# A change to a kernel

A Trainium2 kernel in raw Bass for eight cores. Each change is traced through the code before it is run; then its result is given, and at the end why.

## The inputs

From the reference program:

~~~python
kernel_name = 'mk_macaron_d1_jaxref_1024_4acb8f'
def setup_inputs(seed: int = 0):
    np.random.seed(seed)
    _w = jnp.asarray
    def _L0_attn_setup():
        import jax, jax.numpy as jnp
        import numpy as np
        N_HEADS = 16
        key = jax.random.key(seed)
        k1, k2 = jax.random.split(key)
        B, N, D = (2, 2048, 1024)
        hidden_states = jax.random.normal(k1, (B, N, D), dtype=jnp.float32)
        std = 0.02 / np.sqrt(2.0 * 24 * D)
        queries_weight = jax.random.normal(k2, (D, D), dtype=jnp.float32) * std
        return {'hidden_states': hidden_states, 'queries_weight': queries_weight}
    _L0_attn_in = _L0_attn_setup()
    def _L0_ffn_setup():
        import jax, jax.numpy as jnp
        import numpy as np
        B, N, D = (4, 2048, 1024)
        SPARSITY = 0.01
        key = jax.random.key(seed)
        k1, k2, k3 = jax.random.split(key, 3)
        x = jax.random.normal(k1, (B, N, D), dtype=jnp.float32)
        spatial = jax.random.normal(k2, (D, D), dtype=jnp.float32) * 0.02
        freq = jnp.fft.fft(spatial, axis=-1)
        k = int(D * SPARSITY)
        mag = jnp.abs(freq)
        kth = jax.lax.top_k(mag, k)[0][:, -1:]
        w_sparse = jnp.where(mag >= kth, freq, 0.0 + 0j)
        bias = jax.random.normal(k3, (D,), dtype=jnp.float32) * 0.01
        return {'x': x, 'w_freq_real': jnp.real(w_sparse).astype(jnp.float32), 'w_freq_imag': jnp.imag(w_sparse).astype(jnp.float32), 'bias': bias}
    _L0_ffn_in = _L0_ffn_setup()
    _d = {
        "L0_attn_hidden_states": _L0_attn_in["hidden_states"],
        "L0_attn_queries_weight": _L0_attn_in["queries_weight"],
        "L0_ffn_w_freq_real": _L0_ffn_in["w_freq_real"],
        "L0_ffn_w_freq_imag": _L0_ffn_in["w_freq_imag"],
        "L0_ffn_bias": _L0_ffn_in["bias"],
    }
    _x0 = _d["L0_attn_hidden_states"]
    _d["L0_attn_hidden_states"] = jax.random.normal(jax.random.fold_in(jax.random.key(seed), 1), (8, 4096, 1024), dtype=_x0.dtype)
    del _x0
    return _d
~~~

## The kernel

This version passes the check below. Parts that the changes do not touch are left out, as marked.

~~~python
import contextlib
import numpy as np
import concourse.bass as bass
import concourse.mybir as mybir
from concourse.bass_utils import run_bass_kernel_spmd
F32 = mybir.dt.float32
F16 = mybir.dt.float16
F32R = mybir.dt.float32r
BF16 = mybir.dt.bfloat16
AF = mybir.ActivationFunctionType
ALU = mybir.AluOpType
AX = mybir.AxisListType
D = 1024
T = 4096
NG = T // 128
NP = NG // 2
NH = 16
EPS = 1e-5
SPL = 128.0
SPH = 80.0
WS = 256.0
QK = 1.0 / 512.0
VS = 8.0
VA = (1.0 - 1.0 / (VS * VS)) ** 0.5
TINY = 1e-36
TS = 4096.0
NSLOT = 6
RING = [(1, 0), (1, 1)]
# ... lines 29 to 32 left out
RPOS = {item: i + 2 for i, item in enumerate(RING)}
BANKS = [0, 1, 4, 5, 2, 3, 6, 7]
GSLOT = {(0, 0): 0, (1, 0): 512, (1, 1): 1024, (0, 1): 1536}
def build_program():
    nc = bass.Bass("TRN2", target_bir_lowering=False)
    d_x = nc.dram_tensor("x", [T, D], F32, kind="ExternalInput")
    d_wq = nc.dram_tensor("wq", [D, D], F32, kind="ExternalInput")
    d_wra = nc.dram_tensor("wra", [512, D], F32, kind="ExternalInput")
    d_wrb = nc.dram_tensor("wrb", [512, D], F32, kind="ExternalInput")
    d_wia = nc.dram_tensor("wia", [512, D], F32, kind="ExternalInput")
    d_wib = nc.dram_tensor("wib", [512, D], F32, kind="ExternalInput")
    d_row0 = nc.dram_tensor("row0", [1, 2 * D], F32, kind="ExternalInput")
    d_bias = nc.dram_tensor("bias", [D], F32, kind="ExternalInput")
    d_tab = nc.dram_tensor("tab", [D, 1024], F16, kind="ExternalInput")
    d_mask = nc.dram_tensor("mask128", [128, 128], F32, kind="ExternalInput")
    d_id = nc.dram_tensor("ident", [128, 128], F32, kind="ExternalInput")
    d_out = nc.dram_tensor("out", [T, D], F32, kind="ExternalOutput")
    with contextlib.ExitStack() as S0:
        E0 = S0.enter_context
        with contextlib.ExitStack() as S2:
            ps_all = S2.enter_context(nc.psum_tensor("ps_all", [128, 4096], F32))
        ps_T = E0(nc.psum_tensor("ps_T", [128, 1024], F32))
        ps_A = [E0(nc.psum_tensor("ps_A0", [128, 1024], F32)),
                E0(nc.psum_tensor("ps_A1", [128, 1024], F32))]
        ps_S = E0(nc.psum_tensor("ps_S", [128, 512], F32))
        ps_B = E0(nc.psum_tensor("ps_B", [128, 512], F32))
        def sem(name):
            return E0(nc.semaphore(name))
# ... lines 61 to 98 left out
        m_mv = {k: sem("m_mv%d" % k) for k in (1, 2, 3)}
        m_ve = {k: sem("m_ve%d" % k) for k in (1, 2, 3)}
        m_rs = {k: sem("m_rs%d" % k) for k in (1, 2, 3)}
        m_n = {k: sem("m_n%d" % k) for k in (1, 2, 3)}
        m_b = {k: sem("m_b%d" % k) for k in (1, 3)}
        m_t = {k: sem("m_t%d" % k) for k in (1, 2, 3)}
        m_pu = {k: sem("m_pu%d" % k) for k in (1, 2, 3)}
# ... lines 106 to 125 left out
        s_ones = E0(nc.sbuf_tensor("s_ones", [128, 128], F32))
        smask = E0(nc.sbuf_tensor("smask", [128, 128], F32))
        sid = E0(nc.sbuf_tensor("sid", [128, 128], F32))
        gq = E0(nc.sbuf_tensor("gq", [128, 16], F32))
        sexp = E0(nc.sbuf_tensor("sexp", [128, 2], F32))
        snv = E0(nc.sbuf_tensor("snv", [128, 2], F32))
        scal = E0(nc.sbuf_tensor("scal", [128, 12], F32))
        bnst = {k: [E0(nc.sbuf_tensor("bnst%d%d" % (k, j), [128, 12], F32)) for j in range(2)]
                for k in (1, 2, 3)}
        mv = {k: [E0(nc.sbuf_tensor("mv%d%d" % (k, j), [128, 4], F32)) for j in range(2)]
              for k in (1, 2, 3)}
        rstd = {k: [E0(nc.sbuf_tensor("rstd%d%d" % (k, j), [128, 2], F32)) for j in range(2)]
                for k in (1, 2, 3)}
        with contextlib.ExitStack() as S1:
            E1 = S1.enter_context
            tst = E1(nc.sbuf_tensor("tst", [128, 8192], F16))
            fold = E1(nc.sbuf_tensor("fold", [128, 2048], F32))
            gf = E1(nc.sbuf_tensor("gf", [128, 2048], F32))
            tU = E1(nc.sbuf_tensor("tU", [128, 4096], F32R))
            tV = E1(nc.sbuf_tensor("tV", [128, 4096], F32R))
            gX = E1(nc.sbuf_tensor("gX", [128, 8192], F32R))
            gY = E1(nc.sbuf_tensor("gY", [128, 8192], F32R))
            with contextlib.ExitStack() as S4:
                row0 = S4.enter_context(nc.sbuf_tensor("row0_sb", [1, 2048], F32))
            uX = [E1(nc.sbuf_tensor("uX0", [128, 4096], F32R))]
            uY = [E1(nc.sbuf_tensor("uY0", [128, 4096], F32R))]
            with contextlib.ExitStack() as S4:
                E4 = S4.enter_context
                wst = [E4(nc.sbuf_tensor("wst0", [128, 4096], F32)),
                       E4(nc.sbuf_tensor("wst1", [128, 4096], F32))]
            uX.append(E1(nc.sbuf_tensor("uX1", [128, 4096], F32R)))
            uY.append(E1(nc.sbuf_tensor("uY1", [128, 4096], F32R)))
            junk = E1(nc.sbuf_tensor("junk", [128, 2048], F32))
        nA = [E0(nc.sbuf_tensor("nA%d" % j, [128, 1024], F32)) for j in range(2)]
        R = [E0(nc.sbuf_tensor("R%d" % j, [128, 1024], F32)) for j in range(2)]
        with contextlib.ExitStack() as S1:
            wqA = S1.enter_context(nc.sbuf_tensor("wqA", [128, 4096], F32))
        R += [E0(nc.sbuf_tensor("R%d" % j, [128, 1024], F32)) for j in range(2, NSLOT)]
        with contextlib.ExitStack() as S1:
            wqB = S1.enter_context(nc.sbuf_tensor("wqB", [128, 4096], F32))
        qU = E0(nc.sbuf_tensor("qU", [128, 2048], F16))
        qV = E0(nc.sbuf_tensor("qV", [128, 2048], F16))
        E0(nc.sbuf_tensor("pad5", [128, 1024], F32))
        qX = E0(nc.sbuf_tensor("qX", [128, 2048], F16))
        qY = E0(nc.sbuf_tensor("qY", [128, 2048], F16))
        sX = [E0(nc.sbuf_tensor("sX%d" % j, [128, 2048], F16)) for j in range(2)]
        sY = [E0(nc.sbuf_tensor("sY0", [128, 2048], F16))]
        with contextlib.ExitStack() as S1:
            vc = S1.enter_context(nc.sbuf_tensor("vc", [128, 1024], F32))
        sY.append(E0(nc.sbuf_tensor("sY1", [128, 2048], F16)))
        wMX = E0(nc.sbuf_tensor("wMX", [128, 8192], F16))
        with contextlib.ExitStack() as S1:
            vt = S1.enter_context(nc.sbuf_tensor("vt", [128, 2048], F32))
        vU = [E0(nc.sbuf_tensor("vU%d" % j, [128, 1024], F16)) for j in range(2)]
        vV = [E0(nc.sbuf_tensor("vV%d" % j, [128, 1024], F16)) for j in range(2)]
        sU = [E0(nc.sbuf_tensor("sU0", [128, 1024], F16))]
        sV = [E0(nc.sbuf_tensor("sV0", [128, 1024], F16))]
        wMY = E0(nc.sbuf_tensor("wMY", [128, 8192], F16))
        with contextlib.ExitStack() as S1:
            mst = [S1.enter_context(nc.sbuf_tensor("mst%d" % j, [128, 2048], F32))
                   for j in range(2)]
        sM = [E0(nc.sbuf_tensor("sM%d" % j, [128, 1024], F32)) for j in range(2)]
        n2 = [E0(nc.sbuf_tensor("n2%d" % j, [128, 1024], F32)) for j in range(2)]
        wQX = E0(nc.sbuf_tensor("wQX", [128, 8192], F16))
        sU.append(E0(nc.sbuf_tensor("sU1", [128, 1024], F16)))
        sV.append(E0(nc.sbuf_tensor("sV1", [128, 1024], F16)))
        E0(nc.sbuf_tensor("pad2", [128, 3072], F32))
        wQY = E0(nc.sbuf_tensor("wQY", [128, 8192], F16))
        pU = [E0(nc.sbuf_tensor("pU%d" % j, [128, 1024], F16)) for j in range(2)]
        E0(nc.sbuf_tensor("pad3", [128, 1024], F32))
        pV = [E0(nc.sbuf_tensor("pV%d" % j, [128, 1024], F16)) for j in range(2)]
        E0(nc.sbuf_tensor("pad4", [128, 1024], F32))
        pU.append(E0(nc.sbuf_tensor("pU2", [128, 1024], F16)))
        pV.append(E0(nc.sbuf_tensor("pV2", [128, 1024], F16)))
        sqj = E0(nc.sbuf_tensor("sqj", [128, 1024], F32))
        sbias = E0(nc.sbuf_tensor("sbias", [128, 1024], F32))
        block = E0(nc.Block())
        def tile128(buf, ob, j):
            return buf[:, 1024 * ob + 128 * j:1024 * ob + 128 * (j + 1)]
        def qbank(P, half):
            return 1 - half if P == NP - 1 else half
        def bank(i):
            return ps_all[:, 512 * i:512 * (i + 1)]
        def wqsrc(j):
            return (wqB if j < 4 else wqA)[:, 1024 * (j % 4):1024 * (j % 4 + 1)]
        def sc_(m, i):
            return scal[:, 6 * m + i:6 * m + i + 1]
        def sy_load(sy, g):
            sy.dma_start(R[g % NSLOT][:, :], d_x[128 * g:128 * (g + 1), :]
                         ).then_inc(m_dx[g % NSLOT], 16)
        @block.sync
        def _(sy):
            for t in range(4):
                if t >= 2:
                    sy.wait_ge(m_fold, 2 * (t - 1))
                for n, src_ in enumerate((d_wra, d_wrb, d_wia, d_wib)):
                    sy.dma_start(wst[t % 2][:, 1024 * n:1024 * (n + 1)],
                                 src_[128 * t:128 * (t + 1), :]
                                 ).then_inc((m_dwr if n < 2 else m_dwi)[t % 2], 16)
                if t == 0:
                    sy.dma_start(row0[:, :], d_row0.ap()).then_inc(m_drow, 16)
                sy.dma_start(tst[:, 2048 * t:2048 * (t + 1)].rearrange("p (n a) -> p n a", a=1024),
                             d_tab[256 * t:256 * (t + 1), :].rearrange("(n p) a -> p n a", p=128)
                             ).then_inc(m_dtab[t], 16)
            sy.dma_start(smask[:, :], d_mask.ap()).then_inc(m_dsm, 16)
            sy.dma_start(sid[:, :], d_id.ap()).then_inc(m_dsm, 16)
            sy.dma_start(sbias[:, :], d_bias.ap().unsqueeze(0).broadcast_to([128, D])
                         ).then_inc(m_dbias, 16)
            sy.wait_ge(m_tu, 4)
            sy.wait_ge(m_tv, 4)
            for g in range(2):
                sy_load(sy, g)
            sy.wait_ge(m_gx, 8)
            sy.wait_ge(m_gy, 8)
            sy.wait_ge(m_gq, 4)
            for h in range(2):
                for j in range(4):
                    if h:
                        sy.wait_ge(m_qq, j + 1)
                    r0 = 512 * h + 128 * j
                    sy.dma_start(wqA[:, 1024 * j:1024 * (j + 1)], d_wq[r0:r0 + 128, :]
                                 ).then_inc(m_dq[h], 16)
            sy.wait_ge(m_v, 4)
            for j in range(4):
                sy.dma_start(wqB[:, 1024 * j:1024 * (j + 1)], d_wq[128 * j:128 * (j + 1), :]
                             ).then_inc(m_dq[2], 16)
            sy.wait_ge(m_qx, 4)
            sy.wait_ge(m_qy, 4)
            for g in range(2, NSLOT):
                sy_load(sy, g)
            for g in range(NG - 1):
                sy.wait_ge(m_e[3], g + 1)
                sy.dma_start(d_out[128 * g:128 * (g + 1), :], R[g % NSLOT][:, :]
                             ).then_inc(m_do[g % NSLOT], 16)
                if g + NSLOT < NG:
                    sy.wait_ge(m_do[g % NSLOT], 16 * (g // NSLOT + 1))
                    sy_load(sy, g + NSLOT)
            for h in range(2):
                sy.wait_ge(m_eh, h + 1)
                sy.dma_start(d_out[128 * (NG - 1):T, 512 * h:512 * (h + 1)],
                             R[(NG - 1) % NSLOT][:, 512 * h:512 * (h + 1)]
                             ).then_inc(m_doh, 16)
            for s in range(NSLOT):
                sy.wait_ge(m_do[s], 16 * len(range(s, NG - 1, NSLOT)))
            sy.wait_ge(m_doh, 32)
            sy.wait_ge(m_dsm, 32)
            sy.wait_ge(m_dbias, 16)
        def gp_scales(gp, m, undo):
# ... lines 274 to 280 left out
            gp.tensor_scalar(sc_(m, 2), sc_(m, 0), WS * (SPH - 1.0), None,
                             op0=ALU.mult).then_inc(m_sc[m], 1)
            gp.tensor_scalar(sc_(m, 3), sc_(m, 0), WS * SPH, None,
                             op0=ALU.mult).then_inc(m_sc[m], 1)
            gp.tensor_scalar(sc_(m, 4), sc_(m, 1), undo / WS, None,
                             op0=ALU.mult).then_inc(m_sc[m], 1)
        def gp_rstd(gp, k, g):
            gp.wait_ge(m_mv[k], g + 1)
            if g >= 2:
                gp.wait_ge(m_n[k], g - 1)
            r2 = rstd[k][g % 2]
            if k == 1:
                gp.tensor_scalar(r2[:, 0:1], mv[k][g % 2][:, 1:2], EPS, None,
                                 op0=ALU.add).then_inc(m_ve[k], 1)
            else:
                vs2 = VS * VS if k == 2 else 1.0
                gp.tensor_scalar(r2[:, 0:1], mv[k][g % 2][:, 3:4], 1.0 / D / vs2, EPS / vs2,
                                 op0=ALU.mult, op1=ALU.add).then_inc(m_ve[k], 1)
            gp.wait_ge(m_ve[k], g + 1)
            gp.tensor_tensor(r2[:, 1:2], r2[:, 0:1], sexp[:, 0:1], op=ALU.pow).then_inc(m_rs[k], 1)
        def gp_bias(gp, k, g):
            r = R[g % NSLOT]
            gp.wait_ge(m_n[k], g + 1)
            gp.tensor_tensor(r[:, :], r[:, :], sbias[:, :], op=ALU.add).then_inc(m_b[k], 1)
        @block.gpsimd
        def _(gp):
            gp.memset(s_ones[:, :], 1.0).then_inc(m_ones, 1)
            gp.memset(sexp[:, 0:1], -0.5).then_inc(m_exp, 1)
            gp.memset(sexp[:, 1:2], 0.5).then_inc(m_exp, 1)
            gp.wait_ge(m_exp, 2)
            gp_rstd(gp, 1, 0)
            gp_rstd(gp, 1, 1)
            gp_scales(gp, 0, 0.5)
            gp.wait_ge(m_bh, 1)
            gp.wait_ge(m_my, 2)
            gp_bias(gp, 1, 0)
            gp.wait_ge(m_my, 4)
            gp_bias(gp, 1, 1)
            gp_scales(gp, 1, 1.0 / QK)
            gp.wait_ge(m_v, 4)
            for j in range(2):
                gp.memset(sU[j][:, :], 0.0).then_inc(m_sz, 1)
                gp.memset(sV[j][:, :], 0.0).then_inc(m_sz, 1)
            gp_rstd(gp, 2, 0)
            for P in range(NP):
                a, b, a1, b1, a2, b2 = [2 * P - 2 + i for i in range(6)]
                gp_rstd(gp, 2, b1)
                if P < NP - 1:
                    gp_rstd(gp, 1, a2)
                if P:
                    gp.wait_ge(m_n[2], b1 + 1)
                    gp_bias(gp, 3, b)
                if P < NP - 1:
                    gp_rstd(gp, 1, b2)
                    gp.wait_ge(m_n[1], b2 + 1)
                    gp_bias(gp, 1, a2)
                    gp_bias(gp, 1, b2)
                gp_rstd(gp, 3, a1)
                if P < NP - 1:
                    gp_rstd(gp, 2, a2)
                    gp.wait_ge(m_n[2], a2 + 1)
                gp_bias(gp, 3, a1)
                gp_rstd(gp, 3, b1)
            gp_bias(gp, 3, NG - 1)
        def pe_transpose(pe, k, g, src):
            pe.wait_ge(m_n[k], g + 1)
            for i in range(8):
                last = pe.matmul(ps_T[:, 128 * i:128 * (i + 1)], src[:, 128 * i:128 * (i + 1)],
                                 sid[:, :], is_transpose=True,
                                 start=(i % 4 == 0), stop=(i % 4 == 3))
            last.then_inc(m_t[k], 1)
        def pe_t_read(pe, k, g):
            pe.wait_ge(m_pu[k], g + 1)
            pe.wait_ge(m_pv[k], g + 1)
        def pe_ffn(pe, k, g, a, parts):
            i = RPOS[k, g] % 3
            for part in parts:
                if part == 0:
                    pe.wait_ge(m_pu[k], g + 1)
                if part == 4:
                    pe.wait_ge(m_pv[k], g + 1)
                plane, w = ((pU[i], wMX), (pV[i], wMY))[part // 4]
                for kb in range(2 * (part % 4), 2 * (part % 4) + 2):
                    for h in range(2):
                        last = pe.matmul(ps_A[a][:, 512 * h:512 * (h + 1)],
                                         plane[:, 128 * kb:128 * (kb + 1)],
                                         w[:, 1024 * kb + 512 * h:1024 * kb + 512 * (h + 1)],
                                         start=(part == 0 and kb == 0),
                                         stop=(part == 7 and kb == 7))
                if part == 7:
                    last.then_inc(m_f[k], 1)
        def pe_ffn_halves(pe, g, a):
            i = RPOS[3, g] % 3
            pe.wait_ge(m_pu[3], g + 1)
            for h in range(2):
                for n, (plane, w) in enumerate(((pU[i], wMX), (pV[i], wMY))):
                    if n == 1 and h == 0:
                        pe.wait_ge(m_pv[3], g + 1)
                    for kb in range(8):
                        last = pe.matmul(ps_A[a][:, 512 * h:512 * (h + 1)],
                                         plane[:, 128 * kb:128 * (kb + 1)],
                                         w[:, 1024 * kb + 512 * h:1024 * kb + 512 * (h + 1)],
                                         start=(n == 0 and kb == 0), stop=(n == 1 and kb == 7))
                last.then_inc(m_fh, 1)
        def pe_first(pe, g, blocks, opens, closes):
            i = RPOS[1, g] % 3
            if opens:
                pe.wait_ge(m_pu[1], g + 1)
            for n, (plane, w) in enumerate(((pU[i], wMX), (pV[i], wMY))):
                if opens and n:
# ... lines 391 to 400 left out
        def pe_query(pe, P, blocks):
            for ob in blocks:
                slot = ps_A[qbank(P, ob // 4)][:, 256 * (ob % 4):256 * (ob % 4 + 1)]
                for kb in range(8):
                    pe.matmul(slot, tile128(wQX, kb, ob), qU[:, 256 * kb:256 * (kb + 1)],
                              start=(kb == 0), stop=False)
                if P == 0 and ob == 0:
                    pe.wait_ge(m_pv[2], 2)
                    pe.wait_ge(m_qy, 8)
                for kb in range(8):
                    last = pe.matmul(slot, tile128(wQY, kb, ob), qV[:, 256 * kb:256 * (kb + 1)],
                                     start=False, stop=(kb == 7))
                if ob % 2:
                    last.then_inc(m_q, 1)
        def pe_score(pe, g, w):
            P, j = g // 2, g % 2
            dst = ps_T
            pe.wait_ge(m_px, 4 * P + 2 * w + 2)
            pe.wait_ge(m_py, 4 * P + 2 * w + 2)
            for p in range(4 * w, 4 * w + 4):
                t0 = 256 * p + 128 * j
                for n, (kk, qq) in enumerate(((qU, qX), (qV, qY))):
                    for half in range(2):
                        c0 = 512 * half + 128 * (p % 4)
                        rows = slice(64 * half, 64 * half + 64)
                        last = pe.matmul(dst[:, c0:c0 + 128], kk[rows, t0:t0 + 128],
                                         qq[rows, t0:t0 + 128],
                                         start=(p % 4 == 0 and n == 0), stop=(p % 4 == 3 and n == 1),
                                         tile_position=(64 * half, 0), skip_group_check=True)
            last.then_inc(m_s, 1)
# ... lines 431 to 474 left out
        def _(pe):
# ... lines 476 to 496 left out
            for at in range(4):
# ... lines 498 to 507 left out
                for i, (n, x, y) in enumerate(order):
                    if at == 2 and i == 2:
                        pe_t_read(pe, 1, 0)
                    if at == 3 and i == 3:
                        pe.wait_ge(m_vt, 6)
                        pe.wait_ge(m_qq, 8)
                        pe.matmul(ps_A[0][:, 0:8], s_ones[:, :], gq[:, 8:16], start=True,
                                  stop=True).then_inc(m_nm, 1)
                    if at == 0 and i < 2:
                        pe.wait_ge(m_ux, 8 + BANKS.index(n) + 1)
                        pe.wait_ge(m_uy, 8 + BANKS.index(n) + 1)
                    if at == 0 and i == 2:
# ... lines 520 to 523 left out
                        pe.matmul(ps_all[:, 3584:3588], s_ones[:, :], gq[:, 0:4], start=True,
                                  stop=True).then_inc(m_nm, 1)
                    b = bank(4 * (at % 2) + n)
                    for r in range(4 * y, 4 * y + 4):
# ... lines 528 to 549 left out
            for P in range(NP - 1):
# ... lines 551 to 563 left out
                    pe_ffn(pe, 3, b, 1, range(4))
                if P:
                    pe_t_read(pe, 2, b1)
                    pe_transpose(pe, 1, a2, nA[0])
                    pe_ffn(pe, 3, b, 1, range(4, 8))
                    pe.wait_ge(m_e[3], a + 1)
                else:
                    pe.wait_ge(m_pu[2], 2)
                    pe.wait_ge(m_qx, 8)
                    pe.wait_ge(m_e[1], 1)
                pe_query(pe, P, (0, 1))
                if P:
                    pe_t_read(pe, 1, a2)
                    pe_transpose(pe, 1, b2, nA[1])
                else:
                    pe_transpose(pe, 1, a2, nA[0])
                pe_query(pe, P, (2, 3))
                if P:
                    pe.wait_ge(m_e[3], b + 1)
                else:
                    pe_t_read(pe, 1, a2)
                    pe_transpose(pe, 1, b2, nA[1])
                    pe.wait_ge(m_e[1], b1 + 1)
                pe_query(pe, P, (4,))
                pe_t_read(pe, 1, b2)
                pe_score(pe, a1, 0)
                pe_query(pe, P, (5, 6))
                pe.wait_ge(m_ma, 4 * P + 1)
# ... lines 592 to 616 left out
            P = NP - 1
# ... lines 618 to 657 left out
            pe_ffn(pe, 3, a1, 0, range(4, 8))
            pe.wait_ge(m_e[3], NG - 2)
            pe_ffn_halves(pe, b1, 1)
        def sc_round(se, k, g):
            se.wait_ge(m_t[k], g + 1)
            if k == 2:
                t3 = ps_T[:, :].rearrange("p (f q) -> p f q", q=128)
                u3 = qU[:, :].rearrange("p (f q) -> p f q", q=256)
                q0 = 128 * (g % 2)
                if g >= 2:
                    se.wait_ge(m_q, 4 * (g // 2))
                    se.wait_ge(m_s, 4 * (g // 2))
                else:
                    se.wait_ge(m_qy, 6)
                se.activation(u3[:, :, q0:q0 + 128], t3, AF.Copy,
                              scale=1.0 / SPH).then_inc(m_pu[2], 1)
                if g >= 2:
                    se.wait_ge(m_o, 2 * (g - 1))
                se.activation(vU[g % 2][:, :], n2[g % 2][:, :], AF.Copy,
                              scale=VA / VS).then_inc(m_vu, 1)
                return
            i = RPOS[k, g]
            if i >= 5:
                kk, gg = RING[i - 5]
                se.wait_ge(m_f[kk], gg + 1)
            se.activation(pU[i % 3][:, :], ps_T[:, :], AF.Copy,
                          scale=1.0 / SPH).then_inc(m_pu[k], 1)
        def sc_query(se, P, b):
            se.wait_ge(m_q, 4 * P + b + 1)
            if P:
                se.wait_ge(m_o, 4 * P)
            se.activation(qX[:, 512 * b:512 * (b + 1)],
                          ps_A[qbank(P, b // 2)][:, 512 * (b % 2):512 * (b % 2 + 1)], AF.Copy,
                          scale=QK / VS * (SPH - 1.0)).then_inc(m_px, 1)
        def sc_score(se, g, w):
            n = 4 * (g // 2) + 2 * w + g % 2
            se.wait_ge(m_ma, n + 1)
            if g >= 2:
                se.wait_ge(m_o, 2 * (g - 1))
            se.activation(sX[g % 2][:, 1024 * w:1024 * (w + 1)], sM[n % 2][:, :], AF.Copy,
                          scale=VA / VS).then_inc(m_ax, 1)
        def sc_state(se, g):
            se.wait_ge(m_st, g + 1)
            if g:
                se.wait_ge(m_o, 2 * g)
            else:
                se.wait_ge(m_sz, 4)
            s4 = sU[(g + 1) % 2][:, :].rearrange("p (f h c) -> p f h c", h=2, c=64)
            for half in range(2):
                rows = slice(64 * half, 64 * half + 64)
                se.activation(s4[rows, :, half, :],
                              ps_S[rows, :].rearrange("p (f c) -> p f c", c=64),
                              AF.Copy, scale=1.0 / SPH).then_inc(m_su, 1)
        def sc_var(se, k, g):
            m = mv[k][g % 2]
            if g >= 2:
                se.wait_ge(m_n[k], g - 1)
            if k == 2:
                se.wait_ge(m_e[1], g + 1)
                se.activation(m[:, 2:3], m[:, 0:1], AF.Copy, scale=-1.0 / D).then_inc(m_mu[2], 1)
            else:
                se.wait_ge(m_e[2], 2 * g + 2)
# ... lines 720 to 722 left out
            se.activation(sqj[:, :], R[g % NSLOT][:, :], AF.Square, bias=m[:, 2:3],
                          accum_out=m[:, 3:4]).then_inc(m_mv[k], 1)
        def sc_table(se, t, plane):
            r0 = 4 * (t // 2) + t % 2
            dst, done = ((tU, m_tu), (tV, m_tv))[plane]
            se.wait_ge(m_dtab[t], 16)
            se.activation(dst[:, :].rearrange("p (r a) -> p r a", a=512)[:, r0:r0 + 3:2, :],
                          tst[:, 2048 * t:2048 * (t + 1)].rearrange(
                              "p (n a) -> p n a", a=1024)[:, :, 512 * plane:512 * (plane + 1)],
                          AF.Copy, scale=1.0 / TS).then_inc(done, 1)
        def sc_spec(se, t):
            for n, (sem_g, count) in enumerate(((m_gc, 2 * t + 2), (m_gs, 2 * t + 3))):
                se.wait_ge(sem_g, count)
                se.activation(gX[:, 2048 * t + 1024 * n:2048 * t + 1024 * (n + 1)],
                              gf[:, 1024 * n:1024 * (n + 1)], AF.Copy,
                              scale=SPL - 1.0).then_inc(m_gx, 1)
        def sc_specsum(se, t):
            if t:
                se.wait_ge(m_gq, t)
            se.activation(junk[:, :], gf[:, :], AF.Square,
                          accum_out=gq[:, t:t + 1]).then_inc(m_gq, 1)
        def sc_u(se, x, steps):
            for i in steps:
                b = BANKS[i]
                se.wait_ge(m_u, 8 * x + i + 1)
                if x:
                    se.wait_ge(m_fold, 8)
                else:
                    se.wait_ge(m_gs, 3)
                se.activation(uX[x][:, 512 * b:512 * (b + 1)], bank(b), AF.Copy,
                              scale=SPL - 1.0).then_inc(m_ux, 1)
        def sc_qsum(se, j):
            if j:
                se.wait_ge(m_qq, j)
            se.activation(junk[:, 1024:2048], wqA[:, 1024 * (j % 4):1024 * (j % 4 + 1)], AF.Square,
                          accum_out=gq[:, 8 + j:9 + j]).then_inc(m_qq, 1)
        @block.scalar
        def _(se):
# ... lines 761 to 811 left out
            for i, j in enumerate((4, 5, 6, 7, 0, 1, 2, 3)):
                if j == 0:
                    se.wait_ge(m_dq[2], 64)
                se.activation(wQX[:, 1024 * j:1024 * (j + 1)], wqsrc(j),
                              AF.Copy, scale=sc_(1, 2)).then_inc(m_qx, 1)
                if i == 5:
                    sc_var(se, 2, 0)
# ... lines 819 to 850 left out
        def ve_stats(ve, g):
            r, st = R[g % NSLOT], bnst[1][g % 2]
            ve.wait_ge(m_dx[g % NSLOT], 16 * (g // NSLOT + 1))
            for h in range(2):
                ve.bn_stats(st[:, 6 * h:6 * h + 6], r[:, 512 * h:512 * (h + 1)]
                            ).then_inc(m_bn[1], 1)
            ve.wait_ge(m_bn[1], 2 * g + 2)
            ve.bn_aggr(mv[1][g % 2][:, 0:2], st[:, :].rearrange("p (c s) -> p c s", s=6)
                       ).then_inc(m_mv[1], 1)
        def ve_norm(ve, k, g, dst):
            ve.wait_ge(m_mv[k], g + 1)
            ve.wait_ge(m_rs[k], g + 1)
            m = mv[k][g % 2]
            if k == 1:
                ve.tensor_scalar(dst[:, :], R[g % NSLOT][:, :], m[:, 0:1],
                                 rstd[k][g % 2][:, 1:2], op0=ALU.subtract,
                                 op1=ALU.mult).then_inc(m_n[k], 1)
            else:
                ve.tensor_scalar(dst[:, :], R[g % NSLOT][:, :], m[:, 2:3],
                                 rstd[k][g % 2][:, 1:2], op0=ALU.add,
                                 op1=ALU.mult).then_inc(m_n[k], 1)
        def ve_rest(ve, k, g):
            ve.wait_ge(m_pu[k], g + 1)
            if k == 2:
                q0 = 128 * (g % 2)
                t3 = ps_T[:, :].rearrange("p (f q) -> p f q", q=128)
                u3 = qU[:, :].rearrange("p (f q) -> p f q", q=256)
                v3 = qV[:, :].rearrange("p (f q) -> p f q", q=256)
                ve.scalar_tensor_tensor(v3[:, :, q0:q0 + 128],
                                        u3[:, :, q0:q0 + 128], 1.0 - SPH, t3,
                                        op0=ALU.mult, op1=ALU.add).then_inc(m_pv[2], 1)
                return
            i = RPOS[k, g] % 3
            ve.scalar_tensor_tensor(pV[i][:, :], pU[i][:, :], 1.0 - SPH,
                                    ps_T[:, :], op0=ALU.mult,
                                    op1=ALU.add).then_inc(m_pv[k], 1)
        def ve_value(ve, g):
            ve.wait_ge(m_vu, g + 1)
            if g >= 2:
                ve.wait_ge(m_o, 2 * (g - 1))
            ve.scalar_tensor_tensor(vV[g % 2][:, :], vU[g % 2][:, :], -VS * VA,
                                    n2[g % 2][:, :], op0=ALU.mult,
                                    op1=ALU.add).then_inc(m_vv, 1)
        def ve_ffn(ve, k, g, a):
            r = R[g % NSLOT]
            ve.wait_ge(m_b[k], g + 1)
            ve.wait_ge(m_f[k], g + 1)
            if k == 1:
                if g >= 2:
                    ve.wait_ge(m_mu[2], g - 1)
                ve.scalar_tensor_tensor(r[:, :], ps_A[a][:, :], sc_(0, 4), r[:, :], op0=ALU.mult,
                                        op1=ALU.add, accum_out=mv[2][g % 2][:, 0:1]
                                        ).then_inc(m_e[1], 1)
            else:
                ve.scalar_tensor_tensor(r[:, :], ps_A[a][:, :], sc_(0, 4), r[:, :], op0=ALU.mult,
                                        op1=ALU.add).then_inc(m_e[3], 1)
        def ve_query(ve, P, b):
            ve.wait_ge(m_px, 4 * P + b + 1)
            ve.scalar_tensor_tensor(qY[:, 512 * b:512 * (b + 1)],
                                    ps_A[qbank(P, b // 2)][:, 512 * (b % 2):512 * (b % 2 + 1)],
                                    QK / VS * SPH,
                                    qX[:, 512 * b:512 * (b + 1)], op0=ALU.mult,
                                    op1=ALU.subtract).then_inc(m_py, 1)
        def ve_mask(ve, g, w):
            src = ps_T
            n = 4 * (g // 2) + 2 * w + g % 2
            ve.wait_ge(m_s, n + 1)
            if n >= 2:
                ve.wait_ge(m_ax, n - 1)
                ve.wait_ge(m_ay, n - 1)
            ve.tensor_tensor(sM[n % 2][:, :].rearrange("p (h q) -> p h q", q=128),
                             src[:, :].rearrange("p (h q) -> p h q", q=128),
                             smask[:, :].unsqueeze(1).broadcast_to([128, 8, 128]),
                             op=ALU.mult).then_inc(m_ma, 1)
        def ve_score(ve, g, w):
            n = 4 * (g // 2) + 2 * w + g % 2
            ve.wait_ge(m_ma, n + 1)
            ve.wait_ge(m_ax, n + 1)
            ve.scalar_tensor_tensor(sY[g % 2][:, 1024 * w:1024 * (w + 1)],
                                    sX[g % 2][:, 1024 * w:1024 * (w + 1)], -VS * VA,
                                    sM[n % 2][:, :], op0=ALU.mult,
                                    op1=ALU.add).then_inc(m_ay, 1)
        def ve_state(ve, g):
            u4 = sU[(g + 1) % 2][:, :].rearrange("p (f h c) -> p f h c", h=2, c=64)
            v4 = sV[(g + 1) % 2][:, :].rearrange("p (f h c) -> p f h c", h=2, c=64)
            for half in range(2):
                rows = slice(64 * half, 64 * half + 64)
                ve.wait_ge(m_su, 2 * g + half + 1)
                ve.scalar_tensor_tensor(v4[rows, :, half, :], u4[rows, :, half, :], 1.0 - SPH,
                                        ps_S[rows, :].rearrange("p (f c) -> p f c", c=64),
                                        op0=ALU.mult, op1=ALU.add).then_inc(m_sv, 1)
        def ve_att(ve, g, w):
            r = R[g % NSLOT][:, 512 * w:512 * (w + 1)]
            ve.wait_ge(m_o, 2 * g + w + 1)
            if g >= 2:
                ve.wait_ge(m_mu[3], g - 1)
            ve.scalar_tensor_tensor(r, ps_B[:, :], sc_(1, 4), r, op0=ALU.mult,
                                    op1=ALU.add, accum_out=mv[3][g % 2][:, w:w + 1]
                                    ).then_inc(m_e[2], 1)
        def ve_wq(ve, i):
            j = (4, 5, 6, 7, 0, 1, 2, 3)[i]
            ve.wait_ge(m_dq[2] if j < 4 else m_dq[1], 64)
            ve.wait_ge(m_qx, i + 1)
            ve.scalar_tensor_tensor(wQY[:, 1024 * j:1024 * (j + 1)], wqsrc(j), sc_(1, 3),
                                    wQX[:, 1024 * j:1024 * (j + 1)],
                                    op0=ALU.mult, op1=ALU.subtract).then_inc(m_qy, 1)
        def ve_pairs(ve, t):
            w = wst[t % 2]
            f3 = fold[:, :].rearrange("p (h m c) -> p h m c", h=2, m=2)
            a3 = w[:, :].rearrange("p (n h c) -> p n h c", n=4, h=2)
            if t:
                ve.wait_ge(m_gs, 2 * t + 1)
            ve.wait_ge(m_dwr[t % 2], 32 * (t // 2 + 1))
            ve.tensor_tensor(f3[:, :, 0, :], a3[:, 0, :, :], a3[:, 1, :, :],
                             op=ALU.add).then_inc(m_fold, 1)
            ve.wait_ge(m_dwi[t % 2], 32 * (t // 2 + 1))
            ve.tensor_tensor(f3[:, :, 1, :], a3[:, 2, :, :], a3[:, 3, :, :],
                             op=ALU.subtract).then_inc(m_fold, 1)
# ... lines 969 to 988 left out
        def ve_grest(ve, t):
            for n in range(2):
                g0 = 2048 * t + 1024 * n
                ve.wait_ge(m_gx, 2 * t + n + 1)
                ve.scalar_tensor_tensor(gY[:, g0:g0 + 1024], gf[:, 1024 * n:1024 * (n + 1)], SPL,
                                        gX[:, g0:g0 + 1024].bitcast(F32),
                                        op0=ALU.mult, op1=ALU.subtract).then_inc(m_gy, 1)
        def ve_urest(ve, x, steps):
            for i in steps:
                b = BANKS[i]
                ve.wait_ge(m_ux, 8 * x + i + 1)
                ve.scalar_tensor_tensor(uY[x][:, 512 * b:512 * (b + 1)], bank(b), SPL,
                                        uX[x][:, 512 * b:512 * (b + 1)].bitcast(F32),
                                        op0=ALU.mult, op1=ALU.subtract).then_inc(m_uy, 1)
        @block.vector
        def _(ve):
# ... lines 1005 to 1026 left out
            for at in range(4):
# ... lines 1028 to 1047 left out
                ve.tensor_tensor(m2[:, 1024:2048], vt[:, 0:1024], vt[:, 1024:2048],
                                 op=ALU.subtract).then_inc(m_mf, 1)
                if at == 2:
                    ve.wait_ge(m_nm, 2)
                    ve.tensor_reduce(snv[:, 1:2], ps_A[0][:, 0:8], axis=AX.X,
                                     op=ALU.add).then_inc(m_nv, 1)
                for n in range(2):
# ... lines 1055 to 1058 left out
                    ve.scalar_tensor_tensor(wMY[:, 1024 * ab:1024 * (ab + 1)],
                                            m2[:, 1024 * n:1024 * (n + 1)], sc_(0, 3),
                                            wMX[:, 1024 * ab:1024 * (ab + 1)],
                                            op0=ALU.mult, op1=ALU.subtract).then_inc(m_my, 1)
            ve.wait_ge(m_dsm, 32)
            ve.wait_ge(m_sc[1], 6)
# ... lines 1065 to 1068 left out
            for P in range(NP):
                a, b, a1, b1, a2, b2 = [2 * P - 2 + i for i in range(6)]
                more = P < NP - 1
                if P:
# ... lines 1073 to 1075 left out
                    if more:
                        ve_stats(ve, a2)
                    ve.wait_ge(m_t[2], b + 1)
                    ve_norm(ve, 2, b1, n2[1])
                else:
# ... lines 1081 to 1094 left out
                        ve_rest(ve, 2, b1)
                    ve_ffn(ve, 3, a, 0)
                if more:
                    if P:
                        ve.wait_ge(m_t[3], a + 1)
                    else:
                        ve.wait_ge(m_t[1], 1)
                    ve_norm(ve, 1, a2, nA[0])
                if P and more:
                    ve_rest(ve, 2, b1)
                ve_value(ve, b1)
                if more:
                    ve_stats(ve, b2)
                    ve_rest(ve, 1, a2)
                    if P:
                        ve.wait_ge(m_t[3], b + 1)
                    else:
                        ve.wait_ge(m_t[1], 2)
                    ve_norm(ve, 1, b2, nA[1])
                    if P:
                        ve_ffn(ve, 3, b, 1)
                ve_query(ve, P, 0)
                if more:
                    ve_rest(ve, 1, b2)
# ... lines 1119 to 1132 left out
                if more:
                    ve_ffn(ve, 1, a2, 0)
                    ve_att(ve, b1, 0)
                    ve.wait_ge(m_t[1], a2 + 1)
                    ve_norm(ve, 3, a1, nA[0])
                    ve_state(ve, b1)
                    ve.wait_ge(m_t[2], a1 + 1)
                    ve_norm(ve, 2, a2, n2[0])
                    ve_att(ve, b1, 1)
                    ve_rest(ve, 3, a1)
                    ve.wait_ge(m_t[1], b2 + 1)
                    ve_norm(ve, 3, b1, nA[1])
                else:
                    ve_att(ve, b1, 0)
# ... lines 1147 to 1152 left out
            ve_ffn(ve, 3, NG - 2, 0)
            ve.wait_ge(m_b[3], NG)
            for h in range(2):
                r = R[(NG - 1) % NSLOT][:, 512 * h:512 * (h + 1)]
                ve.wait_ge(m_fh, h + 1)
                ve.scalar_tensor_tensor(r, ps_A[1][:, 512 * h:512 * (h + 1)], sc_(0, 4), r,
                                        op0=ALU.mult, op1=ALU.add).then_inc(m_eh, 1)
    return nc
_DFT_CACHE = {}
# ... lines 1162 to 1179 left out
def kernel(L0_attn_hidden_states, L0_attn_queries_weight,
# ... lines 1181 to 1198 left out
    shared = {
        "wq": wq, "bias": bias, "tab": cc["tab"], "mask128": cc["mask"], "ident": cc["ident"],
        "wra": np.ascontiguousarray(wra), "wrb": np.ascontiguousarray(wrb),
        "wia": np.ascontiguousarray(wia), "wib": np.ascontiguousarray(wib),
        "row0": np.ascontiguousarray(row0),
    }
    in_maps = []
    for b in range(8):
        in_maps.append({"x": np.ascontiguousarray(x[b]), **shared})
    res = run_bass_kernel_spmd(nc, in_maps, core_ids=list(range(8)))
    out = np.empty((8, T, D), dtype=np.float32)
    for b in range(8):
# ... lines 1211 to 1213 left out
~~~

## The check

Each version is built for the chip and then run in the instruction-level simulator with its race detector on. The run must end, and the outputs must be finite and agree with the reference within bounds. A version can fail by a data race, a semaphore race, a deadlock, NaN or inf, wrong values, a read of memory that it has not written, or a refusal by the build. The simulator fills memory that was never written with NaN and refuses most reads of bytes that still belong to an earlier tile. The race detector takes semaphore waits and drains, with what follows from them, as order. Queue order serves between TensorE's matmuls and transposes, except in the row-tile case below; on another engine it does not order a compute instruction's write after an earlier compute instruction's read, whatever the distance. It also counts as data races, when nothing orders them, two engines on one PSUM bank and 32-partition quadrant, reads included; two matmuls from different row tiles of one tiling mode into one bank and quadrant; and two Pool instructions in which different Q7 cores both read or both write the same 16 partitions, the cores being counted from each operand's start partition. A wait on an engine's compute instruction covers its earlier compute instructions. Most reads of SBUF or PSUM bytes last written under another tensor's name are refused, padding included.

## Change 1, to the kernel above

~~~diff
--- before.py
+++ after.py
@@ -36,6 +36,7 @@
 def build_program():
     nc = bass.Bass("TRN2", target_bir_lowering=False)
     d_x = nc.dram_tensor("x", [T, D], F32, kind="ExternalInput")
+    d_xt = nc.dram_tensor("xt", [T, D], F32, kind="ExternalInput")
     d_wq = nc.dram_tensor("wq", [D, D], F32, kind="ExternalInput")
     d_wra = nc.dram_tensor("wra", [512, D], F32, kind="ExternalInput")
     d_wrb = nc.dram_tensor("wrb", [512, D], F32, kind="ExternalInput")
@@ -99,6 +100,10 @@
         m_mv = {k: sem("m_mv%d" % k) for k in (1, 2, 3)}
         m_ve = {k: sem("m_ve%d" % k) for k in (1, 2, 3)}
         m_rs = {k: sem("m_rs%d" % k) for k in (1, 2, 3)}
+        m_dt = [sem("m_dt%d" % i) for i in range(2)]
+        m_dg = sem("m_dg")
+        m_rb = sem("m_rb")
+        m_xr = sem("m_xr")
         m_n = {k: sem("m_n%d" % k) for k in (1, 2, 3)}
         m_b = {k: sem("m_b%d" % k) for k in (1, 3)}
         m_t = {k: sem("m_t%d" % k) for k in (1, 2, 3)}
@@ -136,6 +141,7 @@
               for k in (1, 2, 3)}
         rstd = {k: [E0(nc.sbuf_tensor("rstd%d%d" % (k, j), [128, 2], F32)) for j in range(2)]
                 for k in (1, 2, 3)}
+        dg = E0(nc.sbuf_tensor("dg", [128, 256], F32))
         with contextlib.ExitStack() as S1:
             E1 = S1.enter_context
             tst = E1(nc.sbuf_tensor("tst", [128, 8192], F16))
@@ -189,7 +195,8 @@
         wQX = E0(nc.sbuf_tensor("wQX", [128, 8192], F16))
         sU.append(E0(nc.sbuf_tensor("sU1", [128, 1024], F16)))
         sV.append(E0(nc.sbuf_tensor("sV1", [128, 1024], F16)))
-        E0(nc.sbuf_tensor("pad2", [128, 3072], F32))
+        xT = [E0(nc.sbuf_tensor("xT%d" % j, [128, 1024], F32)) for j in range(2)]
+        E0(nc.sbuf_tensor("pad2", [128, 1024], F32))
         wQY = E0(nc.sbuf_tensor("wQY", [128, 8192], F16))
         pU = [E0(nc.sbuf_tensor("pU%d" % j, [128, 1024], F16)) for j in range(2)]
         E0(nc.sbuf_tensor("pad3", [128, 1024], F32))
@@ -213,6 +220,8 @@
         def sy_load(sy, g):
             sy.dma_start(R[g % NSLOT][:, :], d_x[128 * g:128 * (g + 1), :]
                          ).then_inc(m_dx[g % NSLOT], 16)
+        def sy_xt(sy, g):
+            sy.dma_start(xT[g % 2][:, :], d_xt[128 * g:128 * (g + 1), :]).then_inc(m_dt[g % 2], 16)
         @block.sync
         def _(sy):
             for t in range(4):
@@ -253,7 +262,12 @@
             sy.wait_ge(m_qy, 4)
             for g in range(2, NSLOT):
                 sy_load(sy, g)
+                if g < 4:
+                    sy_xt(sy, g)
             for g in range(NG - 1):
+                if g >= 2 and g + 2 < NG:
+                    sy.wait_ge(m_xr, g - 1)
+                    sy_xt(sy, g + 2)
                 sy.wait_ge(m_e[3], g + 1)
                 sy.dma_start(d_out[128 * g:128 * (g + 1), :], R[g % NSLOT][:, :]
                              ).then_inc(m_do[g % NSLOT], 16)
@@ -349,6 +363,12 @@
                                  sid[:, :], is_transpose=True,
                                  start=(i % 4 == 0), stop=(i % 4 == 3))
             last.then_inc(m_t[k], 1)
+        def pe_spread(pe, g):
+            pe.wait_ge(m_dg, 2 * (g - 1))
+            pe.matmul(ps_T[:, 0:256], s_ones[:, :], dg[:, :], start=True,
+                      stop=True).then_inc(m_rb, 1)
+        def pe_spread_read(pe, g):
+            pe.wait_ge(m_n[1], g + 1)
         def pe_t_read(pe, k, g):
             pe.wait_ge(m_pu[k], g + 1)
             pe.wait_ge(m_pv[k], g + 1)
@@ -564,7 +584,7 @@
                     pe_ffn(pe, 3, b, 1, range(4))
                 if P:
                     pe_t_read(pe, 2, b1)
-                    pe_transpose(pe, 1, a2, nA[0])
+                    pe_spread(pe, a2)
                     pe_ffn(pe, 3, b, 1, range(4, 8))
                     pe.wait_ge(m_e[3], a + 1)
                 else:
@@ -573,19 +593,19 @@
                     pe.wait_ge(m_e[1], 1)
                 pe_query(pe, P, (0, 1))
                 if P:
-                    pe_t_read(pe, 1, a2)
-                    pe_transpose(pe, 1, b2, nA[1])
+                    pe_spread_read(pe, a2)
+                    pe_spread(pe, b2)
                 else:
-                    pe_transpose(pe, 1, a2, nA[0])
+                    pe_spread(pe, a2)
                 pe_query(pe, P, (2, 3))
                 if P:
                     pe.wait_ge(m_e[3], b + 1)
                 else:
-                    pe_t_read(pe, 1, a2)
-                    pe_transpose(pe, 1, b2, nA[1])
+                    pe_spread_read(pe, a2)
+                    pe_spread(pe, b2)
                     pe.wait_ge(m_e[1], b1 + 1)
                 pe_query(pe, P, (4,))
-                pe_t_read(pe, 1, b2)
+                pe_spread_read(pe, b2)
                 pe_score(pe, a1, 0)
                 pe_query(pe, P, (5, 6))
                 pe.wait_ge(m_ma, 4 * P + 1)
@@ -659,7 +679,8 @@
             pe.wait_ge(m_e[3], NG - 2)
             pe_ffn_halves(pe, b1, 1)
         def sc_round(se, k, g):
-            se.wait_ge(m_t[k], g + 1)
+            direct = k == 1 and g >= 2
+            se.wait_ge(m_n[1] if direct else m_t[k], g + 1)
             if k == 2:
                 t3 = ps_T[:, :].rearrange("p (f q) -> p f q", q=128)
                 u3 = qU[:, :].rearrange("p (f q) -> p f q", q=256)
@@ -680,7 +701,8 @@
             if i >= 5:
                 kk, gg = RING[i - 5]
                 se.wait_ge(m_f[kk], gg + 1)
-            se.activation(pU[i % 3][:, :], ps_T[:, :], AF.Copy,
+            src = nA[g % 2] if direct else ps_T
+            se.activation(pU[i % 3][:, :], src[:, :], AF.Copy,
                           scale=1.0 / SPH).then_inc(m_pu[k], 1)
         def sc_query(se, P, b):
             se.wait_ge(m_q, 4 * P + b + 1)
@@ -869,6 +891,26 @@
                 ve.tensor_scalar(dst[:, :], R[g % NSLOT][:, :], m[:, 2:3],
                                  rstd[k][g % 2][:, 1:2], op0=ALU.add,
                                  op1=ALU.mult).then_inc(m_n[k], 1)
+        def ve_diag(ve, g):
+            m, r = mv[1][g % 2], rstd[1][g % 2]
+            ve.wait_ge(m_mv[1], g + 1)
+            ve.wait_ge(m_rs[1], g + 1)
+            if g > 2:
+                ve.wait_ge(m_rb, g - 2)
+            ve.tensor_scalar(dg[:, 0:128], sid[:, :], r[:, 1:2], None,
+                             op0=ALU.mult).then_inc(m_dg, 1)
+            ve.tensor_scalar(dg[:, 128:256], sid[:, :], r[:, 1:2], m[:, 0:1],
+                             op0=ALU.mult, op1=ALU.mult).then_inc(m_dg, 1)
+        def ve_normt(ve, g):
+            dst = nA[g % 2][:, :].rearrange("p (k q) -> p k q", q=128)
+            x3 = xT[g % 2][:, :].rearrange("p (k q) -> p k q", q=128)
+            ve.wait_ge(m_rb, g - 1)
+            ve.wait_ge(m_dt[g % 2], 16 * (g // 2))
+            ve.tensor_tensor(dst, x3, ps_T[:, 0:128].unsqueeze(1).broadcast_to([128, 8, 128]),
+                             op=ALU.mult).then_inc(m_xr, 1)
+            ve.wait_ge(m_xr, g - 1)
+            ve.tensor_tensor(dst, dst, ps_T[:, 128:256].unsqueeze(1).broadcast_to([128, 8, 128]),
+                             op=ALU.subtract).then_inc(m_n[1], 1)
         def ve_rest(ve, k, g):
             ve.wait_ge(m_pu[k], g + 1)
             if k == 2:
@@ -881,8 +923,9 @@
                                         op0=ALU.mult, op1=ALU.add).then_inc(m_pv[2], 1)
                 return
             i = RPOS[k, g] % 3
+            src = nA[g % 2] if k == 1 and g >= 2 else ps_T
             ve.scalar_tensor_tensor(pV[i][:, :], pU[i][:, :], 1.0 - SPH,
-                                    ps_T[:, :], op0=ALU.mult,
+                                    src[:, :], op0=ALU.mult,
                                     op1=ALU.add).then_inc(m_pv[k], 1)
         def ve_value(ve, g):
             ve.wait_ge(m_vu, g + 1)
@@ -1095,24 +1138,26 @@
                         ve_rest(ve, 2, b1)
                     ve_ffn(ve, 3, a, 0)
                 if more:
+                    ve_diag(ve, a2)
+                if P and more:
+                    ve_rest(ve, 2, b1)
+                if more:
                     if P:
                         ve.wait_ge(m_t[3], a + 1)
                     else:
                         ve.wait_ge(m_t[1], 1)
-                    ve_norm(ve, 1, a2, nA[0])
-                if P and more:
-                    ve_rest(ve, 2, b1)
+                    ve_normt(ve, a2)
                 ve_value(ve, b1)
                 if more:
                     ve_stats(ve, b2)
                     ve_rest(ve, 1, a2)
+                    ve_diag(ve, b2)
                     if P:
+                        ve_ffn(ve, 3, b, 1)
                         ve.wait_ge(m_t[3], b + 1)
                     else:
                         ve.wait_ge(m_t[1], 2)
-                    ve_norm(ve, 1, b2, nA[1])
-                    if P:
-                        ve_ffn(ve, 3, b, 1)
+                    ve_normt(ve, b2)
                 ve_query(ve, P, 0)
                 if more:
                     ve_rest(ve, 1, b2)
@@ -1133,14 +1178,14 @@
                 if more:
                     ve_ffn(ve, 1, a2, 0)
                     ve_att(ve, b1, 0)
-                    ve.wait_ge(m_t[1], a2 + 1)
+                    ve.wait_ge(m_pu[1], a2 + 1)
                     ve_norm(ve, 3, a1, nA[0])
                     ve_state(ve, b1)
                     ve.wait_ge(m_t[2], a1 + 1)
                     ve_norm(ve, 2, a2, n2[0])
                     ve_att(ve, b1, 1)
                     ve_rest(ve, 3, a1)
-                    ve.wait_ge(m_t[1], b2 + 1)
+                    ve.wait_ge(m_pu[1], b2 + 1)
                     ve_norm(ve, 3, b1, nA[1])
                 else:
                     ve_att(ve, b1, 0)
@@ -1204,7 +1249,9 @@
     }
     in_maps = []
     for b in range(8):
-        in_maps.append({"x": np.ascontiguousarray(x[b]), **shared})
+        xt = x[b].reshape(NG, 128, 8, 128).transpose(0, 3, 2, 1).reshape(T, D)
+        in_maps.append({"x": np.ascontiguousarray(x[b]), "xt": np.ascontiguousarray(xt),
+                        **shared})
     res = run_bass_kernel_spmd(nc, in_maps, core_ids=list(range(8)))
     out = np.empty((8, T, D), dtype=np.float32)
     for b in range(8):
~~~

### Trace

1. Hunks in order.
 - `d_xt`: new DRAM input.
 - Semaphores `m_dt[0..1]`, `m_dg`, `m_rb`, `m_xr`.
 - `dg` [128,256] F32, 1024 B.
 - `xT[0..1]`, taking 8 KiB from `pad2` (12 KiB becomes 8 + 4).
 - `sy_xt`; preload of xT for groups 2 and 3; in the output loop, `m_xr` wait and `sy_xt(g + 2)`.
 - `pe_spread` into ps_T columns 0:256, `pe_spread_read`; they replace the k=1 transposes and their `pe_t_read` waits for g >= 2.
 - `sc_round` and `ve_rest` read `nA` for k=1, g >= 2.
 - `ve_diag`, `ve_normt`.
 - Vector loop: `ve_rest(2, b1)` moved ahead of the norm, `ve_ffn(3, b, 1)` moved ahead of the b2 norm, two `m_t[1]` waits become `m_pu[1]`.
 - Host: `xt` built and passed.

2. Layout. The host gives row 128g+p, column 128k+q the value x[128g+q, 128k+p]. The old transpose put src[q, 128i+p] at ps_T[p, 128i+q]. These agree. `s_ones.T @ dg` gives every partition rstd[q] in columns 0:128 and rstd[q]*mean[q] in 128:256, so x*rstd - mean*rstd is the norm.

3. Space. Persistent large tensors: nA and R 32 KiB, qU through sY1 36 (68), wMX 16 (84), vU/vV 8, sU0/sV0 4, wMY 16 (112), sM and n2 16 (128), wQX 16, sU1/sV1 4 (148), xT+pad2 12 (160), wQY 16, pU/pad3/pV/pad4 16 (192), pU2/pV2 4, sqj and sbias 8: 204 KiB = 208896 B. Small tensors printed: 1536+64+8+8+48+288+96+48 = 2096 B, about 2500 with 32 B rounding. With dg the sum is about 212416 B against 208 KiB = 212992 B. The printed tensors fit; the scratch-adjusted limit in the Trainium skill's SBUF page is approximately that figure.

4. Operand legality. Does `ve_normt` take two PSUM inputs? Each op has one SBUF input and one PSUM input, within the one-PSUM-input rule of the skill's PSUM page. The output is SBUF F32. `dg` is written by two `tensor_scalar` ops with SBUF pointer scalars of one dtype. The matmul is 256 F32 columns, 1 KiB, inside one bank.

5. dg reuse. ve_diag(2) makes m_dg 2; pe_spread(2) waits 2*(2-1) = 2 and makes m_rb 1. ve_diag(3) waits m_rb >= 1, so it cannot overwrite dg early. For g=31: m_rb >= 29, the count after spread(30). The counts hold.

6. ps_T reuse. `pe_spread_read(a2)` waits m_n[1] >= a2+1, from the second op of ve_normt, which is the last ps_T reader since `sc_round` and `ve_rest` now read `nA`. Before spread(a2) at P >= 1, `pe_t_read(2, b1)` waits both readers of the previous contents. Moving `ve_rest(2, b1)` before `ve_normt` is needed by that wait, and the diff does it. No cycle arises there.

7. nA reuse. ve_norm(3, a1, nA[0]) waits m_pu[1] for ScalarE's read. VectorE's own read in `ve_rest(1, a2)` is covered by `ve_ffn(1, a2, 0)` waiting m_f[1], whose operands include pV. For nA[1], attention results that `ve_att` waits on come from `pe_score`, which waits m_py of queries; part of the vector queue between is left out, so this one is settled only as far as those lines show.

8. RAW inside ve_normt: `ve.wait_ge(m_xr, g - 1)` stands between the two ops; g=2 gives 1, matching one increment per group. The rstd slot: gp_rstd(1, g) waits m_n[1] >= g-1, after ve_diag(g-2) on the same engine, so it covers that read.

9. xT loads. Preload: `for g in range(2, NSLOT)` with `if g < 4` gives xt(2) (m_dt[0] = 16) and xt(3) (m_dt[1] = 16). ve_normt(2) waits 16*(2//2) = 16 and ve_normt(3) waits 16*(3//2) = 16. First trip P=0 is supplied.

10. When is xt(4) issued? In the sync output loop:
 - g=0: no xt; `sy.wait_ge(m_e[3], 1)`, store, then m_do[0] and load of x(6).
 - g=1: no xt; `sy.wait_ge(m_e[3], 2)`, store, load of x(7).
 - g=2: `sy.wait_ge(m_xr, 1)`, then `sy_xt(sy, 4)`.
 So xt(4) sits behind m_e[3] >= 2, that is, groups 0 and 1 both through `ve_ffn(ve, 3, ...)`.

11. Does VectorE reach m_e[3] = 2 before it needs xt(4)? At P=1: a=0, b=1, a1=2, b1=3, a2=4, b2=5. The vector order is `ve_ffn(ve, 3, a, 0)` (m_e[3] = 1), `ve_diag(ve, a2)`, `ve_rest(ve, 2, b1)`, `ve.wait_ge(m_t[3], a + 1)`, `ve_normt(ve, a2)`, `ve_value`, `ve_stats(b2)`, `ve_rest(1, a2)`, `ve_diag(b2)`, and only then `ve_ffn(ve, 3, b, 1)` (m_e[3] = 2). ve_normt(4) waits `m_dt[0]` >= 16*(4//2) = 32, while m_dt[0] is 16.

12. Could anything else raise m_e[3] or m_dt[0]? m_dt is incremented only in `sy_xt`, called at the two printed places. m_e[3] is incremented only in `ve_ffn` with k=3. Group 1's call is the printed one at P=1; its norm ve_norm(3, b1, nA[1]) stands at the very end of P=0 and its gp_bias(3, b) at P=1. An earlier unseen call for group 1 would make the printed call a second one. So the cycle is: ve_normt(4) waits for xt(4); the sync queue is held at m_e[3] >= 2; that needs ve_ffn(3, 1, 1), queued behind ve_normt(4).

13. The general trip has the same shape: xt(2P+2) follows m_e[3] >= 2P, which needs group b = 2P-1, whose update is after ve_normt(2P+2). No schedule escapes, as both queues issue in order. The move of `ve_ffn(3, b, 1)` helps b2 only in VectorE order, not a2.

14. Weighing. Arithmetic, operand rules, the dg and ps_T hand-offs and the printed space sum close. The nA[1] order in step 7 is at most a possible race. The cycle in steps 10 to 12 is certain and is met at P=1. The forecast is that VectorE and the sync queue, then the other engines, stop waiting on each other.

Verdict before the run: it deadlocks (chance of passing: 3 in 100).

### Result

The version deadlocked.

~~~text
DeadlockException: Deadlock detected!
simulate(): machine quiescent with 5 timeline(s) still parked — deadlock:
  Core 0: DVE waits for SP, SP waits for DVE.
  Core 0: DVE is stuck at I-12298 (EventSemaphore, just before kernel.py:909): m_dt0 (Sem167) is 16 and must be >= 32. SP I-113 (DMACopy, kernel.py:224) would add 16, but comes 5 instructions after I-108, where SP is stuck; 13 more instructions would add to it.
  Core 0: SP is stuck at I-108 (EventSemaphore, just before kernel.py:272): m_e3 (Sem192) is 1 and must be >= 2. DVE I-12319 (TensorScalarPtr, kernel.py:948) would add 1, but comes 21 instructions after I-12298, where DVE is stuck; 29 more instructions would add to it.
  Core 0: PE is stuck at I-1998 (EventSemaphore, just before kernel.py:368): m_n1 (Sem172) is 4 and must be >= 5. DVE I-12301 (TensorTensor, kernel.py:912) would add 1, but comes 3 instructions after I-12298, where DVE is stuck; 27 more instructions would add to it.
  Core 0: ACT is stuck at I-10823 (EventSemaphore, just before kernel.py:705): m_n1 (Sem172) is 4 and must be >= 5. DVE I-12301 (TensorTensor, kernel.py:912) would add 1, but comes 3 instructions after I-12298, where DVE is stuck; 27 more instructions would add to it.
  Core 0: PL is stuck at I-383 (EventSemaphore, just before kernel.py:307): m_mv1 (Sem158) is 5 and must be >= 6. DVE I-12309 (BNStatsAggregate, kernel.py:880) would add 1, but comes 11 instructions after I-12298, where DVE is stuck; 26 more instructions would add to it.
~~~

## Trying a fix

Steps 10 to 12 found it: DVE waits for m_dt0 32 (is 16), SP for m_e3 2 (is 1); PE, ACT and PL only follow DVE. The xT refill must be issued two output trips earlier, with its m_xr count raised to match.

~~~diff
--- before.py
+++ after.py
@@ -266,7 +266,7 @@
                     sy_xt(sy, g)
             for g in range(NG - 1):
-                if g >= 2 and g + 2 < NG:
-                    sy.wait_ge(m_xr, g - 1)
-                    sy_xt(sy, g + 2)
+                if g + 4 < NG:
+                    sy.wait_ge(m_xr, g + 1)
+                    sy_xt(sy, g + 4)
                 sy.wait_ge(m_e[3], g + 1)
                 sy.dma_start(d_out[128 * g:128 * (g + 1), :], R[g % NSLOT][:, :]
~~~

Load h now waits for m_xr h - 3, the read of h - 2 in its slot, and for m_e[3] h - 4. So xt(2P+2) needs only trip P-1, and xt(2P+3) also the update of group 2P-2, which precedes both norms. Loads 4 to 31 are issued once each. The raised m_xr waits are met one trip earlier, so the output loop stays live. A race or a stale m_t[1] wait in left-out lines of later trips remains the risk. Chance of passing: 87 in 100.

The patched version passed the check.

The patched version passed, so the simulated run ends with no race reported and outputs within bounds; it was not run on a chip. The patch cures the fault: the refill of `xT` leaves the circular wait and still follows the read of its slot. The two-slot prefetch and the rest of the change stay, and no overlap is given up. The risk named in left-out lines did not show.

## Why change 1 failed

A load must not queue behind a wait that needs its own consumer; the rule follows from the in-order queues. Before the change the first norm read `R`, whose load of group g + 6 follows the store of group g. With six slots, that store's update belongs to an earlier pair trip than the norm. A chip would hang too, since the Trainium skill's page on debugging hangs lists unsatisfiable semaphore waits as a cause.

The trace in hindsight. The trace's forecast was right, and steps 10 to 12 reached the reported cause.

Step 13 is false if "helps b2 only in VectorE order" is read as freeing group 5. In the failing version group 5's copy sits at output trip 3, behind `m_e[3]` >= 3. That needs group 2's `ve_ffn(ve, 3, a, 0)` at P=2, after `ve_normt(ve, 5)` at P=1. The move of `ve_ffn(ve, 3, b, 1)` brings the count only to 2, so b2 would have been blocked as well.

Step 7's nA[1] order rested on left-out vector lines. The patched version keeps those lines, so its pass shows that the checker finds no race there. Step 3's space total, 212416 of about 212800 B, was near the limit; the failing version reached simulation, so the build accepted it.

To carry over. When a prefetch is added to an in-order issuing queue that also waits for results, list every earlier wait on that queue for each refill of a reused slot, not only the first. Check that none needs, directly or through another engine, work queued behind the prefetch's consumer.
